# A change to a kernel

A Trainium2 kernel in raw Bass. Each change is traced through the code before it is run; then its result is given, and at the end why.

## The inputs

From the reference program:

~~~python
kernel_name = 'mk_gnn_resnorm_d2_gnn_r8_9ca7ea'
~~~

The reference program's inputs, by name, type and shape:

~~~text
x: float32 [12500, 160]
src: int32 [200000]
dst: int32 [200000]
edge_attr_4: float32 [200000, 4]
node_vec1: float32 [12500, 1]
L0_gnn_wm000: float32 [64, 1, 64]
L0_gnn_wm011: float32 [64, 1, 32]
L0_gnn_wm101: float32 [32, 1, 32]
L0_gnn_wm110: float32 [32, 1, 64]
L0_gnn_lm0: float32 [64, 64]
L0_gnn_lm1: float32 [32, 32]
L0_gnn_wu000: float32 [64, 64, 64]
L0_gnn_wu011: float32 [64, 32, 32]
L0_gnn_wu101: float32 [32, 64, 32]
L0_gnn_wu110: float32 [32, 32, 64]
L0_gnn_lu0: float32 [64, 64]
L0_gnn_lu1: float32 [32, 32]
L1_gnn_Wm_ss: float32 [64, 64]
L1_gnn_Wm_vv: float32 [32, 64]
L1_gnn_Wm_sv: float32 [64, 32]
L1_gnn_Wm_vs: float32 [32, 32]
L1_gnn_Lm_s: float32 [64, 64]
L1_gnn_Lm_v: float32 [32, 32]
L1_gnn_Wu_ss: float32 [64, 64, 64]
L1_gnn_Wu_vv: float32 [32, 32, 64]
L1_gnn_Wu_sv: float32 [64, 32, 32]
L1_gnn_Wu_vs: float32 [32, 64, 32]
L1_gnn_Lu_s: float32 [64, 64]
L1_gnn_Lu_v: float32 [32, 32]
~~~

## The kernel

This version passes the check below. Parts that the changes do not touch are left out, as marked.

~~~python
from contextlib import ExitStack
import concourse.bass as bass
import numpy as np
from concourse import mybir
ALU = mybir.AluOpType
ACT = mybir.ActivationFunctionType
AX_X = mybir.AxisListType.X
F32 = mybir.dt.float32
I32 = mybir.dt.int32
BF16 = mybir.dt.bfloat16
P = 128
S = 64
V = 32
D = S + 3 * V
HM = 125
# ... lines 16 to 18 left out
LOCAL = D
# ... lines 20 to 22 left out
UB = 8
CB = 2 * UB
PAIRS = UB // 2
QUADS = UB // 4
# ... lines 27 to 29 left out
WROWS = CHANNELS * WIN
SLACK = 24
COUNT_COLS = 4
# ... lines 33 to 38 left out
LEAD = 8
MISS, PAD = 1e6, 2e6
SS = S * S
KV = 2 * V
MIX = V * KV
VV = V * V
QC = VV // P
# ... lines 46 to 54 stand in the diff
    i3 = 1.0 / np.sqrt(3.0)
    if layer == 0:
        m, f0, f1 = 1.0 / np.sqrt(S + V), 1.0 / np.sqrt(S * S + V * V), 1.0 / np.sqrt(2 * S * V)
        return dict(m_ss=m, m_vv=i3 * m, m_sv=m, m_vs=m, l_s=S ** -0.5, l_v=V ** -0.5,
                    u_ss=f0, u_vv=i3 * f0, u_sv=f1, u_vs=f1)
    return dict(m_ss=S ** -0.5, m_vv=i3 * V ** -0.5, m_sv=S ** -0.5, m_vs=V ** -0.5,
                l_s=S ** -0.5, l_v=V ** -0.5, u_ss=1.0 / S, u_vv=i3 / V,
                u_sv=(S * V) ** -0.5, u_vs=(S * V) ** -0.5)
def build(nc, x, src, dst, attr, weights, out):
    N = x.shape[0]
    E = src.shape[0]
    NT = N // HM
# ... lines 67 to 85 left out
    def last_tile(c):
        return min(NT - 1, (2 * UB * (CB // 2 - 1) + P * c + SLACK + WIN) // HM)
    assert all(last_tile(c) <= min(c + 3, NT - 1) for c in range(NCH)) and LAG == 7 and LEAD == 8
    slots = [nc.dram_tensor(f"slots{layer}", [SLOTS + 4 * UB * P, ROW], F32).ap() for layer in range(2)]
    table = [nc.dram_tensor(f"table{layer}", [EDGE + N + WIN, CHANNELS * D], F32).ap() for layer in range(2)]
    spill_sums = [nc.dram_tensor(f"spill_sums{layer}", [ZROWS, D], F32).ap() for layer in range(2)]
    x_mid = nc.dram_tensor("x_mid", [N, D], F32).ap()
    picks_d = nc.dram_tensor("picks", [UNITS, P, UB * P], F32).ap()
    recs_d = nc.dram_tensor("edge_recs", [NCH, P, CB * REC], F32).ap()
    with ExitStack() as whole:
        def sb(name, shape, dt=F32, ctx=whole):
            return ctx.enter_context(nc.sbuf_tensor(name, shape, dt))
        def sem(name):
            return whole.enter_context(nc.semaphore(name))
        def bank(name, n=1):
            return whole.enter_context(nc.psum_tensor(name, [P, 512 * n], F32))
        prods_ps = [bank("prods_ps0", 2), bank("prods_ps1", 2)]
        node_ps = bank("node_ps")
        turn_ps = bank("turn_ps")
        s_ps = bank("s_ps")
        m_ps = bank("m_ps")
        count_ps = [prods_ps[0][:, 0:512], prods_ps[0][:, 512:1024]]
        table_ps = prods_ps[1]
        ident = sb("ident", [P, P])
        after = sb("after", [P, P])
# ... lines 111 to 122 left out
        for layer in range(2):
            t = Named()
            t.bil = sb(f"w_bil{layer}", [P, (SS + MIX) // 2])
            t.vv = sb(f"w_vv{layer}", [P, QC, S])
            t.lin0 = sb(f"w_lin0{layer}", [P, S])
            t.lin1 = sb(f"w_lin1{layer}", [3 * V, 3 * V])
            t.msg_s = sb(f"w_msg_s{layer}", [S, 2 * S + 3 * V])
# ... lines 130 to 136 stand in the diff
        slot = [sb(f"slot{q}", [P, UB], I32) for q in range(4)]
        win = [sb(f"win{q}", [P, PAIRS, D]) for q in range(4)]
        tab = [sb(f"tab{b}", [P, CHANNELS * D]) for b in range(2)]
        tx = [sb(f"tx{b}", [P, D]) for b in range(2)]
        ts_t = sb("ts_t", [S, HM])
        tv_t = sb("tv_t", [3 * V, HM])
        spill_rec = sb("spill_rec", [P, REC])
# ... lines 144 to 146 left out
        spill_rows = sb("spill_rows", [P, D])
        spill_msg = sb("spill_msg", [P, D])
        spill_tab = sb("spill_tab", [P, CHANNELS * D])
# ... lines 150 to 171 left out
        so.trash_slot_i = sb("trash_slot_i", [P, 4 * UB], I32, early)
        so.trash_slot = sb("trash_slot", [P, 4 * UB], F32, early)
        so.trash_i = sb("trash_i", [P, 1], I32, early)
        so.ones_row = sb("ones_row", [P, UB], F32, early)
        so.so_far = sb("so_far", [P, 2, UB], F32, early)
# ... lines 177 to 179 left out
        so.after = sb("after_bf", [P, P], BF16, early)
# ... lines 181 to 183 left out
        so.before = sb("before", [P, 2, NT], F32, early)
        so.rank = sb("rank", [P, 2, UB], F32, early)
        so.place = sb("place", [P, 2, 6, UB], F32, early)
        so.zeros = sb("zero_rows", [P, ZERO * D], F32, early)
# ... lines 188 to 190 left out
        xt = [sb(f"xt{b}", [P, D]) for b in range(2)]
        ys = [sb(f"ys{b}", [P, 2 * S]) for b in range(2)]
        yv = [sb(f"yv{b}", [P, 3, KV]) for b in range(2)]
        yx = [sb(f"yx{b}", [P, 3 * V]) for b in range(2)]
        q3 = sb("q3", [P, 3 * VV])
        ys_t = sb("ys_t", [P, HM])
        a_t = sb("a_t", [S, HM])
# ... lines 198 to 203 stand in the diff
        h = sb("h", [P, D])
        stats = sb("stats", [P, 8])
        sq = sb("sq", [P, D])
        res = [sb(f"res{b}", [P, D]) for b in range(2)]
        spill_in = [sb(f"spill_in{b}", [P, D]) for b in range(2)]
        padded, consts, iotas, zero_made, zeroed = sem("padded"), sem("consts"), sem("iotas"), sem("zero_made"), sem("zeroed")
        piece_in = [sem(f"piece_in{b}") for b in range(3)]
        floats, turned_e, piece_out, keyed, based, spread, edge_made, edge_put = (
            sem(z) for z in ("floats", "turned_e", "piece_out", "keyed", "based", "spread", "edge_made", "edge_put"))
        hot, counted, ranking, placed = sem("hot"), sem("counted"), sem("ranking"), sem("placed")
        tx_in = [sem(f"tx_in{b}") for b in range(2)]
        dma_go, sp_go, edges_clear = sem("dma_go"), sem("sp_go"), sem("edges_clear")
        picks_kept = [sem(f"picks_kept{h}") for h in range(2)]
        flag_ready, spills_turned, squared = sem("flag_ready"), sem("spills_turned"), sem("squared")
        w_zeroed, w_in, w_ready = sem("w_zeroed"), sem("w_in"), sem("w_ready")
        def layer_sems(layer):
# ... lines 220 to 228 stand in the diff
            for n in ("win_in", "scattered"):
                s[n] = [sem(f"{n}{q}_l{layer}") for q in range(4)]
            return s
        LS = [layer_sems(layer) for layer in range(2)]
        block = whole.enter_context(nc.Block())
        def chunk_sweep(eng, chunk):
# ... lines 235 to 260 left out
        def within(k, lo, hi):
            return not isinstance(k, int) or lo <= k < hi
# ... lines 263 to 271 left out
        def fill_ranks(eng, layer, r0, ranks, filled):
# ... lines 273 to 275 left out
            for t0, t1 in ((0, NTP), (NTP, NT)):
                to = rows[t0:t1, r0:r0 + ranks, :] if isinstance(r0, int) else rows[t0:t1, bass.ds(r0, ranks), :]
                eng.dma_start(to.rearrange("t (a r) c -> t a (r c)", a=halves),
                              zero[t0:t1, 0:cols].unsqueeze(1).broadcast_to([t1 - t0, halves, cols])).then_inc(filled, 16)
        @block.sync
        def _(sp):
# ... lines 282 to 345 left out
            def load_recs(layer, k):
                c, ck, cb = k
                s = LS[layer]
                if within(c, 2, NCH):
                    if layer == 0:
                        sp.wait_ge(s["picked"], 4 * c - 4)
                    sp.wait_ge(s["located"], 2 * c - 2)
                sp.dma_start(rec[cb][:, :, :].rearrange("p k f -> p (k f)"), recs_d[bass.ds(c, 1)].rearrange("c p f -> (c p) f")
                             ).then_inc(s["rec_in"][cb], 16)
            def load_windows(layer, k):
# ... lines 356 to 366 left out
                for hh in range(2):
                    q = 2 * cb + hh
                    at = [sp.value_load(base_i[0:1, bass.ds(4 * c + 2 * hh + p, 1)], min_val=0, max_val=N - 1) for p in range(QUADS)]
                    if within(c, 2, NCH):
                        sp.wait_ge(s["msg"], 8 * c + 4 * hh - 12)
# ... lines 372 to 375 left out
                    if layer == 1:
                        sp.dma_start(pick_b[q][:, :], picks_d[bass.ds(2 * c + hh, 1)].rearrange("u r e -> (u r) e")).then_inc(s["win_in"][q], 16)
# ... lines 378 to 394 left out
            def chunk(k):
# ... lines 396 to 402 left out
                for hh in range(2):
                    sp.wait_ge(LS[0]["pick_out"], 4 * c + 2 * hh + 2)
# ... lines 405 to 411 left out
            sp.wait_ge(LS[0]["pick_turned"], 4 * NCH)
            sp.wait_ge(LS[0]["msg"], 8 * NCH)
            for q in range(4):
                sp.wait_ge(LS[0]["scattered"][q], 16 * UB * (UNITS // 4))
            sp.wait_ge(placed, UNITS)
            sp.wait_ge(zeroed, 32 * PIECES)
            def node_step(layer, k, chunk):
                (t, half, b), (c, ck, cb) = k, chunk
                s = LS[layer]
                frm, to = (x, x_mid) if layer == 0 else (x_mid, out)
                if within(t, 0, NT):
                    if within(t, 2, NT):
                        sp.wait_ge(s["h_ready"], t - 1)
                        sp.wait_ge(s["q_mul"], t - 1)
                    rows = rows_of(t)
                    sp.dma_start(xt[b][0:rows, :], frm[bass.ds(t * HM, rows), :]).then_inc(s["x_in"][b], 16)
# ... lines 428 to 439 left out
                if layer == 0 and within(t, 2, NT + 2):
                    store_table(1, (t - 2, half - 1, b))
            def load_spilled(layer, k):
                t, half, b = k
                sp.dma_start(spill_in[b][:, :], spill_sums[layer][bass.ds(t * HM, P), :]).then_inc(LS[layer]["spill_in"][b], 16)
            for layer in range(2):
# ... lines 446 to 449 left out
                sp.wait_ge(s["sp_done"], 1)
# ... lines 451 to 458 left out
        def _(g):
# ... lines 460 to 463 left out
            g.iota(so.trash_slot_i[:, :], [[P, 4 * UB]], base=SLOTS, channel_multiplier=1).then_inc(iotas, 1)
            g.iota(so.node_iota_i[:, :], [[1, HM]], base=0, channel_multiplier=0).then_inc(iotas, 1)
            g.iota(so.trash_i[:, :], [[0, 1]], base=TRASH, channel_multiplier=1).then_inc(iotas, 1)
            g.iota(so.bound_i[:, :], [[4 * UB, NQUAD]], base=2 * UB + SLACK, channel_multiplier=0).then_inc(iotas, 1)
# ... lines 468 to 479 left out
            def scatter(layer, k, hh):
                c, ck, cb = k
                s, q = LS[layer], 2 * cb + hh
                g.wait_ge(s["located"], 2 * c + hh + 1)
                g.wait_ge(s["slotted"], 2 * c + hh + 1)
                if within(c, 2 - 2 * layer, STRIPS[layer]):
                    g.wait_ge(s["filled"][cb], 32 * ck + 32 * layer)
                for p in range(PAIRS):
                    g.wait_ge(s["pay_out"], 8 * c + 4 * hh + p + 1)
                    carry()
                    for j in (2 * p, 2 * p + 1):
                        g.indirect_dma_start(out=slots[layer][:, :], out_offset=bass.IndirectOffsetOnAxis(ap=slot[q][:, j:j + 1], axis=0),
                                             in_=pay[q][:, j, :], in_offset=None).then_inc(s["scattered"][q], 16)
# ... lines 493 to 500 left out
            def spill(layer):
# ... lines 502 to 506 left out
                else:
                    for b in range(2):
                        g.wait_ge(s["t_stored"][b], 32 * (NT // 2))
                    g.wait_ge(LS[0]["q_turned"], 2 * NT)
                g.iota(row_id.bitcast(I32), [[CB * P, NCH], [1, CB]], base=0, channel_multiplier=CB).then_inc(s["sp_ids"], 1)
                with g.If(n_spill > 0):
                    with g.Fori(0, n_spill) as k:
# ... lines 514 to 522 left out
                        carry()
                        g.indirect_dma_start(out=spill_rows[:, :], out_offset=None, in_=spill_sums[layer][:, :],
                                             in_offset=bass.IndirectOffsetOnAxis(ap=spill_idx[:, 2:3], axis=0)).then_inc(s["sp_old"], 16)
                        g.wait_ge(s["sp_index"], 4 * k + 4)
                        carry()
                        g.indirect_dma_start(out=spill_sums[layer][:, :], out_offset=bass.IndirectOffsetOnAxis(ap=spill_idx[:, 2:3], axis=0),
                                             in_=spill_rows[:, :], in_offset=None).then_inc(s["sp_put"], 16)
# ... lines 530 to 549 stand in the diff
                    if within(c, 1, NCH):
                        scatter(1, earlier(chunk), 1)
                    scatter(1, chunk, 0)
            spill(0)
            step_sweep(g, lambda k, chunk: node_step(0, k, chunk))
            scatter(1, (NCH - 1, NCH // 2 - 1, 1), 1)
            spill(1)
            node_sweep(g, lambda k, chunk: node_step(1, k, chunk))
        @block.vector
        def _(ve):
# ... lines 560 to 567 left out
            for q in range(4):
                ve.memset(pay[q][:, :, :], 0.0)
                ve.memset(pick_b[q][:, :], 0.0)
# ... lines 571 to 591 left out
            def keys(pc, cols, groups, src_i, dst_i, loaded, times):
# ... lines 593 to 607 left out
                chain(ve.tensor_scalar(tmp, sv, 0.5, 1.0 / HM, ALU.add, ALU.mult))
                chain(ve.tensor_scalar(bi, tmp, -0.5, None, ALU.add))
                chain(ve.tensor_copy(bk, bi))
                chain(ve.scalar_tensor_tensor(tmp, bk, -float(HM), sv, ALU.mult, ALU.add))
# ... lines 612 to 614 left out
                chain(ve.tensor_tensor(bk, bk, tmp2, ALU.add))
                ve.wait_ge(piece_out, 2 * pc + 2)
                ve.scalar_tensor_tensor(lo, bk, -float(HM), sv, ALU.mult, ALU.add)
# ... lines 618 to 621 left out
                chain(ve.tensor_tensor(quads, dv.rearrange("p (k a) -> p k a", a=4),
                                       s_ps[:, 0:cols // 4].unsqueeze(2).broadcast_to([P, cols // 4, 4]), ALU.subtract))
                chain(ve.tensor_scalar(quads[:, :, 0:2], quads[:, :, 0:2], float(EDGE), None, ALU.add))
                chain(ve.tensor_scalar(tmp, rel, 0.0, None, ALU.is_lt))
                chain(ve.scalar_tensor_tensor(tmp2, rel, float(WIN), tmp, ALU.is_ge, ALU.max))
                chain(ve.tensor_scalar(tmp, bk, float(NT), PAD, ALU.is_ge, ALU.mult))
                chain(ve.scalar_tensor_tensor(so.miss[:, c0:c0 + cols], tmp2, MISS, tmp, ALU.mult, ALU.add))
# ... lines 629 to 633 left out
            def scale(part):
                for layer in range(2):
# ... lines 636 to 641 left out
                    for what, c in (message, node)[part]:
                        last = ve.tensor_scalar(what, what, float(k[c]), None, ALU.mult)
                last.then_inc(w_ready, 1)
            scale(0)
            def select(layer, k, hh):
                c, ck, cb = k
                s = LS[layer]
                e = rec[cb][:, UB * hh:UB * hh + UB, :]
                ve.wait_ge(s["rec_in"][cb], 16 * ck + 16)
                if within(c, 1, NCH):
                    ve.wait_ge(s["pick_turned"], 4 * c + 2 * hh - 2)
                z = pick_e[hh]
                ve.tensor_tensor(z[:, :, :, 0], e[:, :, REL:REL + 1].broadcast_to([P, UB, WIN]),
                                 win_iota[:, :].unsqueeze(1).broadcast_to([P, UB, WIN]), ALU.is_equal).then_inc(s["picked"], 1)
                ve.wait_ge(s["picked"], 4 * c + 2 * hh + 1)
                ve.tensor_tensor(z[:, :, :, 1:CHANNELS], z[:, :, :, 0:1].broadcast_to([P, UB, WIN, CHANNELS - 1]),
                                 e[:, :, DIST:DIST + 4].unsqueeze(2).broadcast_to([P, UB, WIN, CHANNELS - 1]), ALU.mult).then_inc(s["picked"], 1)
            LINKS = 16
            def bucket_rows(g, pb):
                ve.tensor_tensor(so.onehot[:, pb, 0:COUNT_COLS, :],
                                 so.bucket[:, bass.ds(g * COUNT_COLS, COUNT_COLS)].unsqueeze(2).broadcast_to([P, COUNT_COLS, NT]),
                                 so.iota[:, :].unsqueeze(1).broadcast_to([P, COUNT_COLS, NT]), ALU.is_equal).then_inc(hot, 1)
            def rank_unit(k, hh):
# ... lines 665 to 672 left out
                for pb in range(2):
# ... lines 674 to 679 left out
                    link(ve.tensor_tensor(so.before[:, 1 - pb, :], so.before[:, pb, :], cnt[:, COUNT_COLS, :], ALU.add))
                    link(ve.tensor_tensor(pick, cnt[:, 0:COUNT_COLS, :],
                                          so.before[:, pb, :].unsqueeze(1).broadcast_to([P, COUNT_COLS, NT]), ALU.add))
                    link(ve.tensor_tensor(pick, pick, so.onehot[:, pb, 0:COUNT_COLS, :], ALU.mult))
                    link(ve.tensor_reduce(so.rank[:, hh, COUNT_COLS * pb:COUNT_COLS * (pb + 1)], pick, AX_X, ALU.add))
                cols = bass.ds(UB * u, UB)
                rank, so_far = so.rank[:, hh, :], so.so_far[:, hh, :]
                pl = [so.place[:, hh, j, :] for j in range(6)]
                link(ve.tensor_tensor(pl[0], rank, so.miss[:, cols], ALU.add))
                link(ve.tensor_tensor(pl[1], pl[0], so.rank_bound[:, bass.ds(c, 1)].broadcast_to([P, UB]), ALU.is_ge))
                link(ve.scalar_tensor_tensor(pl[2], pl[0], (MISS + PAD) / 2, pl[1], ALU.is_lt, ALU.mult))
                link(ve.tensor_tensor_scan(so_far, so.ones_row[:, :], pl[2], so.so_far[:, 1 - hh, UB - 1:UB], ALU.mult, ALU.add))
                ve.tensor_tensor(spill_at[:, cols], so_far, pl[2], ALU.mult)
                link(ve.scalar_tensor_tensor(pl[3], so.bucket[:, cols], float(CAP), rank, ALU.mult, ALU.add))
                q = 2 * cb + hh
                link(ve.scalar_tensor_tensor(pl[4], pl[3], -1.0, so.trash_slot[:, UB * q:UB * q + UB], ALU.mult, ALU.add))
                link(ve.tensor_tensor(pl[5], pl[1], pl[4], ALU.mult))
                link(ve.tensor_tensor(slot_all[:, cols], pl[3], pl[5], ALU.add))
# ... lines 698 to 712 left out
            ve.tensor_reduce(most[0:1, :], s_ps[0:1, 0:P], AX_X, ALU.max).then_inc(keyed, 1)
# ... lines 714 to 718 left out
            def spill(layer):
# ... lines 720 to 724 left out
                sel, prod = work[:, 0:NCOL], work[:, NCOL:2 * NCOL]
                c16 = [spill_key[:, j:j + 1] for j in range(16)]
                with ve.If(n_spill > 0):
                    with ve.Fori(0, n_spill) as k:
# ... lines 729 to 734 left out
                        link(ve.tensor_scalar(c16[0], c16[0], 1.0, None, ALU.add))
                        link(ve.tensor_scalar(sel, spill_at[:, :], c16[0], None, ALU.is_equal))
                        link(ve.tensor_reduce(c16[1], sel, AX_X, ALU.add))
                        link(ve.tensor_tensor(prod, sel, row_id, ALU.mult))
                        link(ve.tensor_reduce(c16[2], prod, AX_X, ALU.add))
# ... lines 740 to 742 left out
                        ve.tensor_scalar(spill_idx[:, 1:2], spill_rec[:, DST:DST + 1], float(EDGE), None, ALU.add).then_inc(s["sp_index"], 1)
                        link(ve.scalar_tensor_tensor(c16[4], spill_rec[:, SRC:SRC + 1], c16[1], c16[3], ALU.mult, ALU.add))
                        ve.tensor_scalar(spill_same[:, 0, :], ident[:, :], c16[4], None, ALU.mult).then_inc(s["sp_keys"], 1)
                        ve.wait_ge(s["sp_sum"], 2 * k + 1)
                        link(ve.tensor_scalar(spill_same[:, 1, :], s_ps[:, 0:P], c16[4], None, ALU.is_equal))
                        link(ve.tensor_tensor(spill_same[:, 0, :], spill_same[:, 1, :], after[:, :], ALU.mult))
                        link(ve.tensor_reduce(c16[5], spill_same[:, 0, :], AX_X, ALU.add))
                        link(ve.tensor_scalar(c16[6], c16[5], 0.0, None, ALU.is_equal))
                        link(ve.tensor_tensor(c16[6], c16[6], c16[1], ALU.mult))
                        link(ve.tensor_tensor(c16[7], spill_rec[:, SRC:SRC + 1], trash[:, :], ALU.subtract))
                        link(ve.tensor_tensor(c16[8], c16[7], c16[6], ALU.mult))
                        ve.tensor_tensor(spill_idx[:, 2:3], c16[8], trash[:, :], ALU.add).then_inc(s["sp_index"], 1)
                        link(ve.tensor_scalar(spill_key[:, 9:13], spill_rec[:, DIST:DIST + 4], c16[1], None, ALU.mult))
                        ve.wait_ge(s["sp_tab"], 16 * k + 16)
                        link(ve.tensor_scalar(spill_msg[:, :], spill_tab[:, 0:D], c16[1], None, ALU.mult))
                        for ch in range(1, CHANNELS):
                            mul = ve.scalar_tensor_tensor(spill_msg[:, :], spill_tab[:, D * ch:D * ch + D], c16[8 + ch], spill_msg[:, :],
                                                          ALU.mult, ALU.add)
                            link(mul)
# ... lines 762 to 764 left out
                        ve.tensor_tensor(spill_rows[:, :], spill_rows[:, :], m_ps[:, 0:D], ALU.add).then_inc(s["sp_index"], 1)
                        assert m == SPILL_LINKS, m
                        ve.wait_ge(s["sp_index"], 4 * k + 4)
                ve.wait_ge(s["sp_done"], 1)
            def one_hot(k):
                t, half, b = k
                s = LS[0]
                ve.wait_ge(s["msgs_in"][b], 16 * half + 16)
                if within(t, 1, NT):
                    ve.wait_ge(s["edges_done"], t)
                ve.tensor_tensor(onehot[:, :, :], msgs[b][:, :, LOCAL:LOCAL + 1].broadcast_to([P, BLOCKS, HM]),
                                 node_iota[:, :].unsqueeze(1).broadcast_to([P, BLOCKS, HM]), ALU.is_equal).then_inc(s["hot"], 1)
            def node_step(layer, k, chunk):
                (t, half, b), (c, ck, cb) = k, chunk
                s = LS[layer]
                nodes = within(t, 1, NT + 1)
                n, nb, nh = t - 1, 1 - b, half if b == 1 else half - 1
                if nodes:
                    X = xt[nb][0:HM, :]
                    ve.wait_ge(s["x_in"][nb], 16 * nh + 16)
                    if within(n, 1, NT):
                        ve.wait_ge(s["upd"], RS_ALL * n)
                        ve.wait_ge(s["h_part"], 3 * n)
                    ve.wait_ge(s["y_out"], 4 * n + 4)
                    def third(r):
                        return work[0:HM, ROUND * (r % 3):ROUND * (r % 3) + ROUND].rearrange("p (w u) -> p w u", u=S)
                    for r in range(R0 + 1):
                        if r < R0:
                            ve.wait_ge(s["prods"], RS_ALL * n + r + 1)
                            if r >= 3:
                                ve.wait_ge(s["upd"], RS_ALL * n + r - 2)
# ... lines 796 to 826 stand in the diff
                    ve.wait_ge(s["h_part"], 3 * n + 2)
                    ve.tensor_reduce(stats[0:HM, 0:1], h[0:HM, :], AX_X, ALU.add).then_inc(s["h_part"], 1)
                    ve.wait_ge(s["h_part"], 3 * n + 3)
                    ve.tensor_scalar(stats[0:HM, 1:2], stats[0:HM, 0:1], -1.0 / D, None, ALU.mult).then_inc(s["h_ready"], 1)
                if layer == 0 and within(t, 0, NT - 1):
                    one_hot(later(k))
            def normalise(layer, k):
                n, half, b = k
                s = LS[layer]
                ve.wait_ge(s["deviation"], 2 * n + 2)
                if within(n, 2, NT):
                    ve.wait_ge(s["stored"][b], 32 * half)
                    if layer == 0:
                        ve.wait_ge(LS[1]["t_turned"], n - 1)
                ve.reciprocal(stats[0:HM, 4:5], stats[0:HM, 3:4]).then_inc(s["normed"], 1)
                ve.wait_ge(s["normed"], 2 * n + 1)
                ve.tensor_scalar(res[b][0:HM, :], h[0:HM, :], stats[0:HM, 1:2], stats[0:HM, 4:5], ALU.add, ALU.mult
                                 ).then_inc(s["normed"], 1)
# ... lines 845 to 852 left out
        def _(te):
            def turn_piece(pc, groups, attr_n):
# ... lines 855 to 858 left out
                for to, frm in ((prods_ps[0][:, 0:512], so.src_f), (prods_ps[0][:, 512:1024], so.dst_f)):
                    for g in range(groups):
                        te.transpose(to[:, P * g:P * g + P], frm[:, g, :], ident[:, :])
                comps = (prods_ps[1][:, 0:512], prods_ps[1][:, 512:1024], node_ps, turn_ps)
                for f, to in enumerate(comps):
                    for g in range(groups):
                        mm = te.transpose(to[:, P * g:P * g + P], attr_n[:, g, :].rearrange("q (e f) -> q f e", f=4)[:, f, :], ident[:, :])
                mm.then_inc(turned_e, 1)
# ... lines 867 to 880 left out
            def table_turn(layer, k, frm, ready):
# ... lines 882 to 884 left out
                te.transpose(turn_ps[0:3 * V, HM:2 * HM], frm[0:HM, S:D], ident[0:HM, 0:HM])
                te.transpose(turn_ps[0:S, 0:HM], frm[0:HM, 0:S], ident[0:HM, 0:HM]).then_inc(s["t_turned"], 1)
# ... lines 887 to 894 left out
            def first_table(k, part):
                m, mh, b = k
                if part == 0:
# ... lines 898 to 903 left out
            def count(g, pb):
# ... lines 905 to 908 left out
                for c in range(1, COUNT_COLS + 1):
                    mm = te.matmul(cnt[:, c * NT:], so.ones[:, :], hots[:, 0:(COUNT_COLS + 1 - c) * NT],
                                   start=False, stop=(c == COUNT_COLS))
                mm.then_inc(counted, 1)
            def turn_pick(layer, k, hh, part):
                c, ck, cb = k
                s = LS[layer]
                te.wait_ge(s["picked"], 4 * c + 2 * hh + 2)
                if within(2 * c + hh + part, 1, 2 * UNITS):
                    te.wait_ge(s["pick_out"], 4 * c + 2 * hh + part)
                for j in range(UB // 2):
                    mm = te.transpose(s_ps[0:WROWS, P * j:P * j + P],
                                      pick_e[hh][:, UB // 2 * part + j, :, :].rearrange("p n c -> p (n c)"), ident[:, :])
                mm.then_inc(s["pick_turned"], 1)
            def messages(layer, k, hh, p, banks):
# ... lines 924 to 926 left out
                if p % 2 == 0 and layer == 0:
                    te.wait_ge(s["pick_out"], 4 * c + 2 * hh + p // 2 + 1)
# ... lines 929 to 931 left out
                if within(before, 1, 8 * NCH):
                    te.wait_ge(s["pay_out"], before)
                to = banks[p % len(banks)]
                for j in range(2):
                    mm = te.matmul(to[:, D * j:D * j + D], (pick_b[q] if layer else pick_n[hh])[0:WROWS, P * (2 * p + j):P * (2 * p + j) + P],
                                   win[q][0:WROWS, p, :], start=True, stop=True)
                mm.then_inc(s["msg"], 1)
# ... lines 939 to 956 left out
            for m in range(LEAD):
                for part in range(2):
                    first_table((m, m // 2, m % 2), part)
# ... lines 960 to 962 left out
            te.wait_ge(LS[0]["pick_out"], 2 * UNITS)
            te.wait_ge(LS[0]["pay_out"], 4 * UNITS)
            te.wait_ge(LS[0]["t_out"], NT)
            te.transpose(s_ps[0:1, 0:P], so.so_far[:, 1, UB - 1:UB], ident[:, :]).then_inc(spills_turned, 1)
# ... lines 967 to 969 left out
            def spill(layer):
                s = LS[layer]
                with te.If(n_spill > 0):
                    with te.Fori(0, n_spill) as k:
# ... lines 974 to 976 left out
                        te.matmul(m_ps[:, 0:D], spill_same[:, 1, :], spill_msg[:, :], start=True, stop=True).then_inc(s["sp_sum"], 1)
                te.wait_ge(s["sp_done"], 1)
            def node_step(layer, k, chunk):
                (t, half, b), (c, ck, cb) = k, chunk
                s, w = LS[layer], wt[layer]
                n, nb = t - 1, 1 - b
                idn = ident[0:HM, 0:HM]
                edges, nodes, rows = within(t, 0, NT), within(t, 1, NT + 1), layer == 0 and within(t, 2, NT + 2)
                units = layer == 0 and within(c, 0, NCH)
                def bilinear(r):
                    if not nodes:
                        return
# ... lines 989 to 997 stand in the diff
                              start=True, stop=True).then_inc(s["prods"], 1)
                def message(hh, p):
                    if units:
                        messages(1, chunk, hh, p, (m_ps, s_ps))
                def turn_q(part):
# ... lines 1003 to 1017 stand in the diff
                        return
                    te.wait_ge(s["hot"], t + 1)
                    te.wait_ge(s["spill_in"][b], 16 * half + 16)
                    for j in range(BLOCKS):
                        te.matmul(node_ps[0:HM, 0:D], onehot[:, j, :], msgs[b][:, j, 0:D], start=(j == 0), stop=False)
                    te.matmul(node_ps[0:HM, 0:D], idn, spill_in[b][0:HM, :], start=False, stop=True).then_inc(s["edges_done"], 1)
                def linear():
                    if not nodes:
                        return
                    te.wait_ge(s["q_turned_out"], 2 * n + 2)
                    if edges:
                        te.wait_ge(s["y_out"], 4 * t + 4)
                    te.matmul(node_ps[0:HM, S:D], v_t[:, :], w.lin1[:, :], start=True, stop=True)
                    te.matmul(node_ps[0:HM, 0:S], ys_t[:, :], w.lin0[:, :], start=True, stop=False)
                    for j in range(QC):
                        mm = te.matmul(node_ps[0:HM, 0:S], q_t[:, j, :], w.vv[:, j, :], start=False, stop=(j == QC - 1))
                    mm.then_inc(s["lin"], 1)
                def turn_y():
                    if not edges:
                        return
                    te.wait_ge(s["y_out"], 4 * t + 4)
                    te.transpose(turn_ps[:, 0:HM], ys[b][0:HM, :], idn)
                    te.transpose(turn_ps[0:S, 2 * HM:3 * HM], ys[b][0:HM, S:2 * S], idn)
                    te.transpose(turn_ps[0:3 * V, HM:2 * HM], yx[b][0:HM, :], idn).then_inc(s["y_turned"], 1)
                m = (t - 2, half - 1, b)
# ... lines 1043 to 1057 left out
                if rows:
                    if nodes:
# ... lines 1060 to 1062 left out
                if rows:
                    free = [(s["lin_out"], 2 * n + 2)] if nodes else []
                    table_rows(1, m, node_ps[0:HM, 0:2 * S + 3 * V], turn_ps[0:HM, 0:3 * (2 * V + S)], *free)
# ... lines 1066 to 1068 left out
                elif nodes:
# ... lines 1070 to 1079 left out
        def _(ac):
# ... lines 1081 to 1091 left out
            def load_msgs(layer, k):
                t, half, b = k
                ac.dma_start(msgs[b][:, :, :], slots[layer][bass.ds(t * CAP, CAP), :].rearrange("(p k) c -> p k c", k=BLOCKS)
                             ).then_inc(LS[layer]["msgs_in"][b], 16)
            def turned_piece(pc, groups):
# ... lines 1097 to 1101 left out
                ac.copy(so.src_e[:, 0:cols], prods_ps[0][:, 0:cols])
                ac.copy(so.dst_e[:, 0:cols], prods_ps[0][:, 512:512 + cols]).then_inc(piece_out, 1)
                edge = so.edge[:, 0:chunks, :, :].rearrange("p c k f -> p (c k) f")
                comps = (prods_ps[1][:, 0:512], prods_ps[1][:, 512:1024], node_ps, turn_ps)
                for f, frm in enumerate(comps):
                    last = ac.copy(edge[:, :, (3, 4, 5, 2)[f]], frm[:, 0:chunks * CB])
# ... lines 1108 to 1111 left out
            def table_turned(layer, k):
# ... lines 1113 to 1117 left out
                ac.copy(ts_t[:, :], turn_ps[0:S, 0:HM])
                ac.copy(tv_t[:, :], turn_ps[0:3 * V, HM:2 * HM]).then_inc(s["t_turn_out"], 1)
            def table_made(layer, k, s_part, v_part):
# ... lines 1121 to 1128 left out
                ac.copy(chans[:, 0:2, 0:S], s_part[:, 0:2 * S].rearrange("p (c f) -> p c f", c=2))
                ac.copy(chans[:, 0:2, S:D].rearrange("p c (j u) -> p c j u", j=3), v[:, :, 0:2 * V].rearrange("p j (c u) -> p c j u", c=2))
                ac.copy(chans[:, 2:5, 0:S], v[:, :, 2 * V:2 * V + S])
                for i in range(3):
                    last = ac.copy(chans[:, 2 + i, S + V * i:S + V * i + V], s_part[:, 2 * S + V * i:2 * S + V * i + V])
                last.then_inc(s["t_out"], 1)
            def pick_out(layer, k, hh, part):
                c, ck, cb = k
                s = LS[layer]
                ac.wait_ge(s["pick_turned"], 4 * c + 2 * hh + part + 1)
                if part == 0 and within(c, 1, NCH):
                    ac.wait_ge(s["msg"], 8 * c + 4 * hh - 4)
                    ac.wait_ge(picks_kept[hh], 16 * c)
                o = UB // 2 * P * part
                ac.copy(pick_n[hh][0:WROWS, o:o + UB // 2 * P], s_ps[0:WROWS, 0:UB // 2 * P]).then_inc(s["pick_out"], 1)
            def located(layer, k, hh):
                c, ck, cb = k
                s, q = LS[layer], 2 * cb + hh
                if within(c, 2, NCH):
                    ac.wait_ge(s["scattered"][q], 16 * UB * ck)
                ac.wait_ge(s["rec_in"][cb], 16 * ck + 16)
                ac.copy(pay[q][:, :, LOCAL:LOCAL + 1], rec[cb][:, UB * hh:UB * hh + UB, LOC:LOC + 1]).then_inc(s["located"], 1)
            def slotted(layer, k, hh):
# ... lines 1152 to 1154 left out
                ac.copy(slot[2 * cb + hh][:, :], slot_all[:, bass.ds(2 * UB * c + UB * hh, UB)]).then_inc(LS[layer]["slotted"], 1)
            def pay_out(layer, k, hh, p, banks):
                c, ck, cb = k
                s, q = LS[layer], 2 * cb + hh
                ac.wait_ge(s["msg"], 8 * c + 4 * hh + p + 1)
                ac.copy(pay[q][:, 2 * p:2 * p + 2, 0:D], banks[p % len(banks)][:, 0:2 * D].rearrange("p (j f) -> p j f", j=2)
                        ).then_inc(s["pay_out"], 1)
            def chunk(k):
# ... lines 1163 to 1165 left out
                for hh in range(2):
                    pick_out(0, k, hh, 0)
                    pick_out(0, k, hh, 1)
                    located(0, k, hh)
                    pay_out(0, k, hh, 0, both)
                    if hh == 1 or within(c, 1, NCH):
                        slotted(0, k if hh else earlier(k), 1 - hh)
                    if hh == 1 and made:
                        first_made(tile_of(k))
                    pay_out(0, k, hh, 1, both)
                    if hh == 0 and made:
                        table_turned(0, tile_of(k))
                    pay_out(0, k, hh, 2, both)
                    pay_out(0, k, hh, 3, both)
# ... lines 1180 to 1190 left out
            slotted(0, (NCH - 1, NCH // 2 - 1, 1), 1)
            def deviation(layer, n):
# ... lines 1193 to 1196 left out
                ac.activation(stats[0:HM, 3:4], stats[0:HM, 2:3], ACT.Sqrt, bias=eps_col[0:HM, :], scale=1.0 / D).then_inc(s["deviation"], 1)
            def node_step(layer, k, chunk):
                (t, half, b), (c, ck, cb) = k, chunk
                s = LS[layer]
                n, nb = t - 1, 1 - b
                edges, nodes, rows = within(t, 0, NT), within(t, 1, NT + 1), layer == 0 and within(t, 2, NT + 2)
                units = layer == 0 and within(c, 0, NCH)
                def paid(hh, p):
                    if units:
                        pay_out(1, chunk, hh, p, (m_ps, s_ps))
                def where(hh):
                    if units:
                        located(1, chunk, hh)
                        slotted(1, chunk, hh)
                def features():
                    if not edges:
                        return
# ... lines 1214 to 1225 stand in the diff
                    ac.wait_ge(s["q_turned"], 2 * n + part + 1)
                    if part == 0 and within(n, 1, NT):
                        ac.wait_ge(s["lin"], n)
                    ac.copy(q_t[:, QC // 2 * part:QC // 2 * (part + 1), :], turn_ps[:, 0:QC // 2 * HM].rearrange("p (c n) -> p c n", n=HM)
                            ).then_inc(s["q_turned_out"], 1)
                def summed():
                    if not edges:
                        return
                    ac.wait_ge(s["edges_done"], t + 1)
                    ac.copy(ys[b][0:HM, S:2 * S], node_ps[0:HM, 0:S]).then_inc(s["y_out"], 1)
                    ac.copy(yv[b][0:HM, :, 0:V], node_ps[0:HM, S:D].rearrange("p (i u) -> p i u", i=3)).then_inc(s["y_out"], 1)
                def linear_out():
                    if not nodes:
# ... lines 1239 to 1242 left out
                    ac.copy(lin[0:HM, 0:S], node_ps[0:HM, 0:S]).then_inc(s["lin_out"], 1)
                    ac.copy(lin[0:HM, S:D].rearrange("p (u i) -> p u i", i=3),
                            node_ps[0:HM, S:D].rearrange("p (i u) -> p u i", i=3)).then_inc(s["lin_out"], 1)
                def turned_y():
# ... lines 1247 to 1249 left out
                    if nodes:
                        ac.wait_ge(s["prods"], RS_ALL * n + RS_ALL)
                        ac.wait_ge(s["lin"], n + 1)
                    ac.copy(ys_t[:, :], turn_ps[:, 0:HM]).then_inc(s["y_turned_out"], 1)
                    ac.copy(a_t[:, :], turn_ps[0:S, 2 * HM:3 * HM]).then_inc(s["y_turned_out"], 1)
                    ac.copy(v_t[:, :], turn_ps[0:3 * V, HM:2 * HM]).then_inc(s["y_turned_out"], 1)
                m = (t - 2, half - 1, b)
                where(0)
                paid(0, 0)
                paid(0, 1)
                if within(t, 2, NT + 2):
                    deviation(layer, t - 2)
# ... lines 1262 to 1268 stand in the diff
                    load_msgs(layer, (t + 2, half + 1, b))
                turned_q(1)
                linear_out()
                paid(1, 0)
                if rows:
                    table_turned(1, m)
                paid(1, 1)
                if rows:
                    table_made(1, m, node_ps[0:HM, 0:2 * S + 3 * V], turn_ps[0:HM, 0:3 * (2 * V + S)])
# ... lines 1278 to 1284 left out
            def one_hot(k):
                t, half, b = k
                s = LS[1]
                ac.wait_ge(s["msgs_in"][b], 16 * half + 16)
# ... lines 1289 to 1295 left out
            def first_msgs(layer):
                for q in range(4):
                    ac.wait_ge(LS[layer]["scattered"][q], 16 * UB * (UNITS // 4))
# ... lines 1299 to 1303 left out
            ac.wait_ge(LS[0]["sp_done"], 1)
            step_sweep(ac, lambda k, chunk: node_step(0, k, chunk))
            first_msgs(1)
            ac.wait_ge(LS[1]["sp_done"], 1)
# ... lines 1308 to 1344 left out
~~~

## The check

Each version is built for the chip and then run in the instruction-level simulator with its race detector on. The run must end, and the outputs must be finite and agree with the reference within bounds. A version can fail by a data race, a semaphore race, a deadlock, NaN or inf, wrong values, a read of memory that it has not written, or a refusal by the build. The simulator fills memory that was never written with NaN and refuses most reads of bytes that still belong to an earlier tile. The race detector takes semaphore waits and drains, with what follows from them, as order. Queue order serves between TensorE's matmuls and transposes, except in the row-tile case below; on another engine it does not order a compute instruction's write after an earlier compute instruction's read, whatever the distance. It also counts as data races, when nothing orders them, two engines on one PSUM bank and 32-partition quadrant, reads included; two matmuls from different row tiles of one tiling mode into one bank and quadrant; and two Pool instructions in which different Q7 cores both read or both write the same 16 partitions, the cores being counted from each operand's start partition. A wait on an engine's compute instruction covers its earlier compute instructions. Most reads of SBUF or PSUM bytes last written under another tensor's name are refused, padding included.

## Change 1, to the kernel above

~~~diff
--- before.py
+++ after.py
@@ -46,9 +46,10 @@
 ROUND = 1024
 R0, R1 = SS // ROUND, MIX // ROUND
 RS_ALL = R0 + R1
-USES = R0 + 3 * R1
-def used(r):
-    return r + 1 if r < R0 else R0 + 3 * (r + 1 - R0)
+DIRECT = (3, 1)
+USES = [R0 + d * R1 for d in DIRECT]
+def used(layer, r):
+    return r + 1 if r < R0 else R0 + DIRECT[layer] * (r + 1 - R0)
 class Named:
     pass
 def layer_scales(layer):
@@ -130,7 +131,8 @@
             t.msg_v = sb(f"w_msg_v{layer}", [3 * V, 3, 2 * V + S])
             wt.append(t)
         rec = [sb(f"rec{b}", [P, CB, REC]) for b in range(2)]
-        pick_b = [sb(f"pick_b{q}", [P, UB * P]) for q in range(4)]
+        picks = sb("picks_sb", [P, 4 * UB * P])
+        pick_b = [picks[:, UB * P * q:UB * P * q + UB * P] for q in range(4)]
         pick_n = pick_b[0:2]
         pick_e = [z[:, 0:UB * WROWS].rearrange("p (j n c) -> p j n c", j=UB, c=CHANNELS) for z in pick_b[2:4]]
         pay = [sb(f"pay{q}", [P, UB, ROW]) for q in range(4)]
@@ -198,6 +200,8 @@
         v_t = sb("v_t", [3 * V, HM])
         work = sb("work", [P, max(3 * ROUND, 2 * NCOL)])
         row_id = q3[:, 0:NCOL]
+        mixed_work = [picks[:, 0:3 * ROUND], work[:, 0:3 * ROUND]]
+        prods_sb = [pay[q].rearrange("p j f -> p (j f)")[:, 0:ROUND] for q in range(2)]
         q_t = sb("q_t", [P, QC, HM])
         upd = sb("upd", [P, D])
         lin = sb("lin", [P, D])
@@ -220,9 +224,11 @@
             s = {}
             for n in ("hot", "edges_done", "y_out", "y_turned", "y_turned_out", "prods", "prods_used", "upd", "q_mul",
                       "q_turned", "q_turned_out", "lin", "lin_out", "h_part", "h_ready", "deviation", "normed",
-                      "picked", "pick_turned", "pick_out", "msg", "pay_out", "located", "slotted",
+                      "msg", "pay_out", "located", "slotted",
                       "t_turned", "t_turn_out", "t_mm", "t_out", "first_fill",
                       "sp_ids", "sp_link", "sp_index", "sp_rec", "sp_keys", "sp_tab", "sp_sum", "sp_old", "sp_put", "sp_done"):
+                s[n] = sem(f"{n}_l{layer}")
+            for n in (("picked", "pick_turned", "pick_out"), ("copied", "mixed_mul", "q_part"))[layer]:
                 s[n] = sem(f"{n}_l{layer}")
             for n in ("msgs_in", "x_in", "stored", "spill_in", "rec_in", "t_stored", "filled"):
                 s[n] = [sem(f"{n}{b}_l{layer}") for b in range(2)]
@@ -530,20 +536,45 @@
                         g.wait_ge(s["sp_put"], 16 * k + 16)
                         carry()
                 g.nop().then_inc(s["sp_done"], 1)
+            def outer(layer, k):
+                n, nh, nb = k
+                s = LS[layer]
+                g.wait_ge(s["x_in"][nb], 16 * nh + 16)
+                g.wait_ge(s["y_out"], 4 * n + 4)
+                if within(n, 1, NT):
+                    g.wait_ge(s["q_turned"], 2 * n)
+                else:
+                    g.wait_ge(s["sp_done"], 1)
+                g.tensor_tensor(q3[0:HM, :].rearrange("p (i u v) -> p i u v", i=3, u=V),
+                                xt[nb][0:HM, S:D].rearrange("p (u i) -> p i u", i=3).unsqueeze(3).broadcast_to([HM, 3, V, V]),
+                                yv[nb][0:HM, :, 0:V].unsqueeze(2).broadcast_to([HM, 3, V, V]), ALU.mult).then_inc(s["q_mul"], 1)
             def node_step(layer, k, chunk):
                 (t, half, b), (c, ck, cb) = k, chunk
                 s = LS[layer]
-                if within(t, 1, NT + 1):
-                    n, nb, nh = t - 1, 1 - b, half if b == 1 else half - 1
-                    g.wait_ge(s["x_in"][nb], 16 * nh + 16)
-                    g.wait_ge(s["y_out"], 4 * n + 4)
-                    if within(n, 1, NT):
-                        g.wait_ge(s["q_turned"], 2 * n)
-                    else:
-                        g.wait_ge(s["sp_done"], 1)
-                    g.tensor_tensor(q3[0:HM, :].rearrange("p (i u v) -> p i u v", i=3, u=V),
-                                    xt[nb][0:HM, S:D].rearrange("p (u i) -> p i u", i=3).unsqueeze(3).broadcast_to([HM, 3, V, V]),
-                                    yv[nb][0:HM, :, 0:V].unsqueeze(2).broadcast_to([HM, 3, V, V]), ALU.mult).then_inc(s["q_mul"], 1)
+                if layer == 0 and within(t, 1, NT + 1):
+                    outer(0, (t - 1, half if b == 1 else half - 1, 1 - b))
+                if layer == 1:
+                    if within(t, 1, NT + 1):
+                        n, nb = t - 1, 1 - b
+                        for j in range(R1):
+                            g.wait_ge(s["copied"], R1 * n + j + 1)
+                            if j == 1:
+                                g.wait_ge(s["upd"], RS_ALL * n + R0)
+                            elif within(n, 1, NT):
+                                g.wait_ge(s["upd"], RS_ALL * n - RS_ALL + R0 + 1)
+                            wk = mixed_work[j][0:HM, :].rearrange("p (i h w k) -> p i h w k", i=3, h=2, k=V)
+                            for i in range(DIRECT[1], 3):
+                                mul = g.tensor_tensor(wk[:, i], prods_sb[j][0:HM, :].rearrange("p (h w k) -> p h w k", h=2, k=V),
+                                                      yv[nb][0:HM, i, :].rearrange("p (h k) -> p h k", h=2).unsqueeze(2).broadcast_to([HM, 2, ROUND // KV, V]),
+                                                      ALU.mult)
+                            mul.then_inc(s["mixed_mul"], 1)
+                    if within(t, 0, NT):
+                        outer(1, k)
+                        n = t
+                        for j in range(2):
+                            g.wait_ge(*((s["q_part"], 2 * n + 1) if j else (s["q_mul"], n + 1)))
+                            add = g.tensor_tensor(q3[0:HM, 0:VV], q3[0:HM, 0:VV], q3[0:HM, VV * (j + 1):VV * (j + 2)], ALU.add)
+                            add.then_inc(s["q_part"], 1)
                 if layer == 0 and within(c, 0, NCH):
                     if isinstance(c, int) and c == 0:
                         g.wait_ge(LS[1]["first_fill"], 32 * PIECES)
@@ -796,31 +827,43 @@
                             ve.tensor_tensor(third(r), prods_ps[r % 2][0:HM, :].rearrange("p (w u) -> p w u", u=S),
                                              X[:, 0:S].unsqueeze(1).broadcast_to([HM, ROUND // S, S]), ALU.mult).then_inc(s["prods_used"], 1)
                         if r > 0:
-                            ve.wait_ge(s["prods_used"], USES * n + used(r - 1))
+                            ve.wait_ge(s["prods_used"], USES[layer] * n + used(layer, r - 1))
                             ve.tensor_reduce(upd[0:HM, ROUND // S * (r - 1):ROUND // S * r], third(r - 1), AX_X, ALU.add).then_inc(s["upd"], 1)
-                if within(t, 2, NT + 2):
-                    normalise(layer, (t - 2, half - 1, b))
-                def mixed(r):
-                    wk = work[0:HM, 0:3 * ROUND].rearrange("p (i w k) -> p i w k", i=3, k=KV)
-                    upd1 = upd[0:HM, S:D].rearrange("p (w i) -> p i w", i=3)
+                def mixed_part(r):
+                    return (work if layer == 0 else mixed_work[r - R0])[0:HM, 0:3 * ROUND].rearrange("p (i w k) -> p i w k", i=3, k=KV)
+                def mixed_mul(r):
+                    wk = mixed_part(r)
                     ve.wait_ge(s["prods"], RS_ALL * n + r + 1)
-                    ve.wait_ge(s["upd"], RS_ALL * n + r)
-                    for i in range(3):
+                    ve.wait_ge(s["upd"], RS_ALL * n + (r if layer == 0 else R0))
+                    for i in range(DIRECT[layer]):
                         ve.tensor_tensor(wk[:, i, :, :].rearrange("p w (h k) -> p h w k", h=2),
                                          prods_ps[r % 2][0:HM, :].rearrange("p (h w k) -> p h w k", h=2, k=V),
                                          yv[nb][0:HM, i, :].rearrange("p (h k) -> p h k", h=2).unsqueeze(2).broadcast_to([HM, 2, ROUND // KV, V]),
                                          ALU.mult).then_inc(s["prods_used"], 1)
-                    ve.wait_ge(s["prods_used"], USES * n + used(r))
+                def mixed_sum(r):
+                    upd1 = upd[0:HM, S:D].rearrange("p (w i) -> p i w", i=3)
+                    ve.wait_ge(s["prods_used"], USES[layer] * n + used(layer, r))
+                    if layer == 1:
+                        ve.wait_ge(s["mixed_mul"], R1 * n + r - R0 + 1)
                     w0 = ROUND // KV * (r - R0)
-                    ve.tensor_reduce(upd1[:, :, w0:w0 + ROUND // KV], wk, AX_X, ALU.add).then_inc(s["upd"], 1)
+                    ve.tensor_reduce(upd1[:, :, w0:w0 + ROUND // KV], mixed_part(r), AX_X, ALU.add).then_inc(s["upd"], 1)
+                if layer == 0 and within(t, 2, NT + 2):
+                    normalise(layer, (t - 2, half - 1, b))
                 if nodes:
-                    mixed(R0)
+                    for r, part in ((R0, mixed_mul), (R0, mixed_sum), (R0 + 1, mixed_mul), (R0 + 1, mixed_sum)) if layer == 0 else (
+                            (R0, mixed_mul), (R0 + 1, mixed_mul)):
+                        part(r)
+                if layer == 1 and within(t, 2, NT + 2):
+                    normalise(layer, (t - 2, half - 1, b))
                 if nodes:
-                    mixed(R0 + 1)
+                    if layer == 1:
+                        mixed_sum(R0)
                     ve.wait_ge(s["lin_out"], 2 * n + 2)
                     if within(n, 1, NT):
                         ve.wait_ge(s["normed"], 2 * n)
                     ve.scalar_tensor_tensor(h[0:HM, :], X, 2.0, lin[0:HM, :], ALU.mult, ALU.add).then_inc(s["h_part"], 1)
+                    if layer == 1:
+                        mixed_sum(R0 + 1)
                     ve.wait_ge(s["upd"], RS_ALL * n + RS_ALL)
                     ve.wait_ge(s["h_part"], 3 * n + 1)
                     ve.tensor_tensor(h[0:HM, :], h[0:HM, :], upd[0:HM, :], ALU.add).then_inc(s["h_part"], 1)
@@ -989,9 +1032,11 @@
                     if r == 0:
                         te.wait_ge(s["y_turned_out"], 3 * n + 3)
                     if r >= 2:
-                        te.wait_ge(s["prods_used"], USES * n + used(r - 2))
+                        te.wait_ge(s["prods_used"], USES[layer] * n + used(layer, r - 2))
                     elif within(n, 1, NT):
-                        te.wait_ge(s["prods_used"], USES * n - USES + used(r + RS_ALL - 2))
+                        te.wait_ge(s["prods_used"], USES[layer] * n - USES[layer] + used(layer, r + RS_ALL - 2))
+                        if layer == 1:
+                            te.wait_ge(s["copied"], R1 * n - R1 + r + 1)
                     upper = a_t[:, :] if r < R0 else ys_t[0:S, :]
                     te.matmul(prods_ps[r % 2][0:HM, 0:512], upper, w.bil[0:S, 512 * r:512 * r + 512], start=True, stop=True)
                     te.matmul(prods_ps[r % 2][0:HM, 512:1024], ys_t[S:P, :], w.bil[S:P, 512 * r:512 * r + 512],
@@ -1003,15 +1048,18 @@
                     if not nodes:
                         return
                     if part == 0:
-                        te.wait_ge(s["q_mul"], n + 1)
+                        te.wait_ge(*((s["q_mul"], n + 1) if layer == 0 else (s["q_part"], 2 * n + 2)))
                         if edges and within(n, 1, NT) and layer == 0:
                             te.wait_ge(LS[1]["t_turned"], n - 1) if within(n, 2, NT) else None
                     else:
                         te.wait_ge(s["q_turned_out"], 2 * n + 1)
                     for j in range(QC // 2):
+                        o = P * (j + part * QC // 2)
+                        if layer == 1:
+                            mm = te.transpose(turn_ps[:, HM * j:HM * j + HM], q3[0:HM, o:o + P], idn)
+                            continue
                         for i in range(3):
-                            o = VV * i + P * (j + part * QC // 2)
-                            mm = te.matmul(turn_ps[:, HM * j:HM * j + HM], q3[0:HM, o:o + P], idn, start=(i == 0), stop=(i == 2))
+                            mm = te.matmul(turn_ps[:, HM * j:HM * j + HM], q3[0:HM, VV * i + o:VV * i + o + P], idn, start=(i == 0), stop=(i == 2))
                     mm.then_inc(s["q_turned"], 1)
                 def sum_edges():
                     if not edges:
@@ -1214,12 +1262,21 @@
                     ac.wait_ge(s["x_in"][b], 16 * half + 16)
                     if within(t, 2, NT):
                         ac.wait_ge(s["y_turned"], t - 1)
-                        ac.wait_ge(s["prods_used"], USES * (t - 1))
+                        ac.wait_ge(s["prods_used"], USES[layer] * (t - 1))
                         ac.wait_ge(s["q_mul"], t - 1)
+                        if layer == 1:
+                            ac.wait_ge(s["mixed_mul"], R1 * (t - 1))
                     xv = xt[b][0:HM, S:D].rearrange("p (u i) -> p i u", i=3)
                     ac.copy(ys[b][0:HM, 0:S], xt[b][0:HM, 0:S]).then_inc(s["y_out"], 1)
                     ac.copy(yx[b][0:HM, :].rearrange("p (i u) -> p i u", i=3), xv)
                     ac.copy(yv[b][0:HM, :, V:KV], xv).then_inc(s["y_out"], 1)
+                def prods_out(j):
+                    if layer == 0 or not nodes:
+                        return
+                    ac.wait_ge(s["prods"], RS_ALL * n + R0 + j + 1)
+                    if within(n, 1, NT):
+                        ac.wait_ge(s["mixed_mul"], R1 * n - R1 + j + 1)
+                    ac.copy(prods_sb[j][0:HM, :], prods_ps[(R0 + j) % 2][0:HM, :]).then_inc(s["copied"], 1)
                 def turned_q(part):
                     if not nodes:
                         return
@@ -1262,7 +1319,9 @@
                 paid(0, 2)
                 paid(0, 3)
                 features()
+                prods_out(0)
                 turned_q(0)
+                prods_out(1)
                 where(1)
                 summed()
                 if within(t, 0, NT - 2):
~~~

### Trace

**1. Hunks in order.**
- Constants: `USES` and `used` become per layer. R0 = 4096/1024 = 4, R1 = 2048/1024 = 2, RS_ALL = 6, `USES` = [10, 6]. `used(1, 4)` = 5 and `used(1, 5)` = 6.
- `pick_b` becomes four 1024-column slices of one tensor, `picks`.
- `mixed_work` aliases `picks[:, 0:3072]` and `work[:, 0:3072]`. `prods_sb` aliases the first 1024 columns of `pay[0]` and `pay[1]`.
- Semaphores: the pick ones stay in layer 0 only. `copied`, `mixed_mul` and `q_part` exist in layer 1 only.
- Pool: `outer` is factored out. In layer 1 Pool multiplies components 1 and 2 of the mixed rounds, runs `outer` one step earlier, and adds the three parts of q3.
- Vector: `mixed` is split into `mixed_mul` and `mixed_sum`. Layer 1 multiplies component 0 only and normalises later.
- TensorE: new `copied` waits; in layer 1 `turn_q` transposes summed q3.
- ScalarE: `prods_out(0)` and `prods_out(1)` copy `prods_ps[0]` and `prods_ps[1]` to SBUF. `features` gains a `mixed_mul` wait.

**2. Semaphore names.** Do layer-1 users of `picked`, `pick_turned` or `pick_out` remain? `select`, `turn_pick` and `pick_out` are called with layer 0 in the printed lines. `messages` waits on `pick_out` under `layer == 0`. `load_recs` waits on `picked` under `layer == 0`. No printed line is left without its semaphore.

**3. Reuse of `picks` in layer 1.** Could a layer-1 message still read `picks`? Those messages run in `node_step(0, ...)` under `units`. Vector's first write to `mixed_work[0]` waits for layer-1 `prods` >= 5, and TensorE issues that matmul after every message. A wait on an engine's compute instruction covers its earlier compute instructions. Pool's writes wait for `copied`, whose ScalarE copy waited for the same `prods`. The reuse is ordered.

**4. Reuse of `pay`.** Could `prods_sb` overwrite a scatter's source? ScalarE runs `first_msgs(1)` before the layer-1 sweep, which waits on `scattered[q]` up to `16 * UB * (UNITS // 4)` for all four q. The DMAs have finished by then. Pool reads `prods_sb` under the name `pay`, the name ScalarE wrote. Pool touches SBUF only here, so the ban on PSUM operands holds.

**5. Work regions, node n.** `third(0)` to `third(3)` use thirds 0, 1, 2, 0 of `work`. Pool j=1 writes thirds 1 and 2 after `upd` >= 6n + 4, when all four reductions are done. Pool j=0 waits for `upd` >= 6n - 1, which for n = 1 is 5, `mixed_sum(4)` of node 0. Vector's next node waits for `upd` >= 6n. For n = 0 nothing earlier used the area within the layer-1 node sweep. These reuses hold.

**6. Reads of the product banks.** Round 4 goes to `prods_ps[0]`, two banks over 125 partitions, so all four quadrants. Who reads it in layer 1?
- ScalarE: `ac.wait_ge(s["prods"], RS_ALL * n + R0 + j + 1)`, then for n >= 1 `mixed_mul` >= 2n - 2 + j + 1, then `ac.copy(prods_sb[j]..., prods_ps[(R0 + j) % 2]...)`.
- Vector: `ve.wait_ge(s["prods"], RS_ALL * n + r + 1)` and `upd` >= 6n + 4, then `tensor_tensor` with `prods_ps[r % 2]`.

At n = 0, j = 0 both wait for `prods` >= 5 on the same bank pair. Does ScalarE follow Vector's read? Its waits contain no `prods_used` of this node: `features` at t = 1 skips its `within(t, 2, NT)` block, and at t = 2 asks for `prods_used` >= 6, node 0's total only. Could the path run through TensorE? The round-4 matmul cannot wait on Vector's read of its own result.

Does Vector follow ScalarE's copy? `copied` is waited on by Pool and by TensorE for the next node, never by Vector before `mixed_mul`. Vector's other waits up to that point are `x_in`, `y_out` 4n + 4 from the previous ScalarE step, `h_part`, `prods` and its own `upd` and `prods_used`. None covers `prods_out(0)`. The layer-1 `normalise`, which waits on ScalarE, comes after both multiplications.

So ScalarE and Vector read one PSUM bank and quadrant with no order. The Trainium skill's page on PSUM says that any two different engines on one bank and quadrant collide, ScalarE reading with Vector reading included. The check counts it as a data race.

Round 5 on `prods_ps[1]` has the same shape: `prods_out(1)` follows `turned_q(0)`, whose wait leads to Pool's `q_part` and not to Vector's round 5.

**7. Overwriting those banks.** TensorE r = 0 of node n waits for `prods_used` >= 6n - 6 + `used(1, 4)` = 6n - 1 and `copied` >= 2n - 1. For r = 1 the values are 6n and 2n. Both readers are covered, so the fault lies between the readers only.

**8. Layout of Pool's products.** The products lie as (h w k), with h = 2, w = 16, k = 32. Vector writes through `wk[:, i, :, :].rearrange("p w (h k) -> p h w k", h=2)`, so element (h, w, k) lands at 64w + 32h + k. Pool's view is `"p (i h w k) -> p i h w k"`, so it lands at 512h + 32w + k. `mixed_sum` reduces `"p (i w k) -> p i w k"` with k = 64. For components 1 and 2, group 0 then sums (h=0, w=0) and (h=0, w=1) in place of the two halves of w = 0. This is a second, finite fault: `upd` is wrong for two vector components of every node in layer 1.

**9. q3 in layer 1.** `outer(1, k)` for n = t waits for `q_turned` >= 2n, the earlier node's transposes. The first add waits for `q_mul` n + 1, the second for `q_part` 2n + 1, and `turn_q` for `q_part` 2n + 2. `y_out` 4n + 4 includes `summed` of the same step. ScalarE's `prods_out` and `turned_q` before `summed` concern node t - 1, whose q was made one step earlier, so no cycle appears. The transpose is fp32 into disjoint 125-column ranges and needs no accumulation.

**10. Weighing.** The unordered bank reads of step 6 are met at the first layer-1 node and follow from the order graph on every schedule. The layout fault of step 8 is also certain, but would show only when the output is compared. The forecast is a data race on the `prods_ps` banks between ScalarE's `prods_out` and Vector's `mixed_mul`, with wrong values behind it.

Verdict before the run: it fails with a data race (chance of passing: 3 in 100).

### Result

The version failed with a data race.

~~~text
PsumBankConflict: PSUM bank conflict (core 0): DVE READ(prods_ps0) and the earlier Activation READ(prods_ps0) both use PSUM bank 0, partitions 0-31, and nothing orders them: the earlier instruction is Activation instruction #6465 and engine DVE is only synchronized with Activation instructions through #6443.
Prior Instruction I-13743 : ACT TensorCopy wait:S[prods_l1]>=5 out=[dt.float32@pay0_set:[[1344, 125], [1, 1024]]] in=[dt.float32@prods_ps0_set:[[1024, 125], [1, 1024]]]  update:S[copied_l1]++1
Current Instruction I-7459 : DVE TensorTensor wait:S[upd_l1]>=4 out=[dt.float32@picks_sb_set:[[4096, 125], [32, 2], [64, 16], [1, 32]]] in=[dt.float32@prods_ps0_set:[[1024, 125], [1, 1024]], dt.float32@yv0_set:[[192, 125], [32, 2], [0, 16], [1, 32]]] op=AluOpType.mult  update:S[prods_used_l1]++1
~~~

## Trying a fix

Step 6 found it: at `S[prods_l1]>=5` the copy I-13743 (Activation #6465) and Vector's multiplication I-7459 both read `prods_ps0`, with Vector synchronised only through #6443. A repair must order the two readers in both rounds; step 8's layout slip needs mending too.

~~~diff
--- before.py
+++ after.py
@@ -563,5 +563,5 @@
                             elif within(n, 1, NT):
                                 g.wait_ge(s["upd"], RS_ALL * n - RS_ALL + R0 + 1)
-                            wk = mixed_work[j][0:HM, :].rearrange("p (i h w k) -> p i h w k", i=3, h=2, k=V)
+                            wk = mixed_work[j][0:HM, :].rearrange("p (i w h k) -> p i h w k", i=3, h=2, k=V)
                             for i in range(DIRECT[1], 3):
                                 mul = g.tensor_tensor(wk[:, i], prods_sb[j][0:HM, :].rearrange("p (h w k) -> p h w k", h=2, k=V),
@@ -1275,4 +1275,5 @@
                         return
                     ac.wait_ge(s["prods"], RS_ALL * n + R0 + j + 1)
+                    ac.wait_ge(s["prods_used"], USES[layer] * n + used(layer, R0 + j))
                     if within(n, 1, NT):
                         ac.wait_ge(s["mixed_mul"], R1 * n - R1 + j + 1)
~~~

The copies now wait for `prods_used` 6n + 5 and 6n + 6, so each follows Vector's read of its bank. Vector waits for nothing from that ScalarE step after `features` before both multiplications, so no cycle shows. Pool's view puts element (h, w, k) at 64w + 32h + k, as `mixed_sum` expects. The left-out TensorE call order and a race hidden behind the first remain the risk; neither looks likely. Chance of passing: 82 in 100.

The patched version passed the check.

The run confirms the patched version as a whole, in the simulator; it was not run on a chip. Each copy now follows Vector's read of its bank pair in both rounds, which cures the race. The patch gives up an overlap: Pool's products for a round, which need that copy, start only after Vector's multiplication for the round. No run tested the layout hunk or the round-5 wait alone.

## Why change 1 failed

The deciding rule comes from the check: two engines on one PSUM bank and 32-partition quadrant count as a race, reads included. A shared wait on the producing matmul orders each reader after it, not the readers against each other. Before the change, Vector alone read the product banks in the printed lines of the node steps.

A chip would be harmed whenever the reads overlap. The Trainium skill's PSUM page measured ScalarE reads against VectorE reads: `PSUM_COLLISION` and mostly wrong data.

The trace in hindsight. The forecast was right, and step 6 decided it. Step 2 overstates its evidence: of the three helpers, only `pick_out` is called in printed lines, while the calls of `select` and `turn_pick` are left out. Step 3's "after every message" rests partly on left-out call order. `USES` = [10, 6], step 5's 6n - 1 = 5 at n = 1, and step 7's 6n - 1 and 2n - 1 hold when recounted.

Step 8's second fault is real by the code, though no run showed it alone. The patched version changes Pool's view to `"p (i w h k) -> p i h w k"`, so it no longer has that fault. The failing run settles the race for `prods_ps0` only; that for `prods_ps1` rests on the code.

To carry over. When a change adds a second engine as reader of a PSUM bank and 32-partition quadrant that another engine already reads, look for waits, direct or through other engines, that order one read after the other; sharing the producing matmul's semaphore does not order them, and there reads that overlap in time collide.
